# A change to a kernel

A Trainium2 kernel in Tile for eight cores. Each change is traced through the code before it is run; then its result is given, and at the end why.

## The inputs

From the reference program:

~~~python
kernel_name = 'mk_xattn_ffn_d2_seqx_r4_18616d'
~~~

The reference program's inputs, by name, type and shape, before any split over the cores:

~~~text
x: bfloat16 [32, 100, 256]
ctx_1024: bfloat16 [32, 361, 256]
L0_xattn_Wq: bfloat16 [256, 256]
L0_xattn_bq: bfloat16 [256]
L0_xattn_Wkv: bfloat16 [256, 512]
L0_xattn_bkv: bfloat16 [512]
L0_ffn_centroids: bfloat16 [8, 256]
L0_ffn_ln_g: bfloat16 [8, 256]
L0_ffn_ln_b: bfloat16 [8, 256]
L0_ffn_w1: bfloat16 [8, 1024, 256]
L0_ffn_b1: bfloat16 [8, 1024]
L0_ffn_w2: bfloat16 [8, 256, 1024]
L0_ffn_b2: bfloat16 [8, 256]
L1_xattn_Wq: bfloat16 [256, 256]
L1_xattn_bq: bfloat16 [256]
L1_xattn_Wk: bfloat16 [256, 256]
L1_xattn_bk: bfloat16 [256]
L1_xattn_Wv: bfloat16 [256, 256]
L1_xattn_bv: bfloat16 [256]
L1_xattn_Wo: bfloat16 [256, 256]
L1_xattn_bo: bfloat16 [256]
L1_xattn_g0: bfloat16 [256]
L1_xattn_b0: bfloat16 [256]
L1_xattn_g1: bfloat16 [256]
L1_xattn_b1: bfloat16 [256]
L1_ffn_Wg: bfloat16 [8, 256]
L1_ffn_W1: bfloat16 [8, 1024, 256]
L1_ffn_b1: bfloat16 [8, 1024]
L1_ffn_Wo: bfloat16 [256, 512]
L1_ffn_bo: bfloat16 [256]
~~~

## The kernel

This version passes the check below. Parts that the changes do not touch are left out, as marked.

~~~python
import concourse.bass as bass
import concourse.tile as tile
from concourse import mybir
F32 = mybir.dt.float32
BF = mybir.dt.bfloat16
ACT = mybir.ActivationFunctionType
ALU = mybir.AluOpType
AX = mybir.AxisListType
EPS = 1e-5
NB, LQ, LK, D = 4, 100, 361, 256
T = NB * LQ
LP = 368
KT = [(0, 120), (120, 120), (240, 121)]
GROUPS = [list(range(8))]
C0, C1 = 64, 128
def input_shard_spec():
    ax = ("core_a", "core_b", "hbm")
    return {
        "x": (ax, None, None),
        "ctx_1024": (ax, None, None),
        "L0_ffn_w1": (ax, None, None),
        "L0_ffn_w2": (ax, None, None),
        "L0_ffn_b1": (ax, None),
        "L0_ffn_ln_g": (ax, None),
        "L0_ffn_ln_b": (ax, None),
        "L1_ffn_W1": (ax, None, None),
        "L1_ffn_b1": (ax, None),
    }
def interleave(*gens):
    st = [[g, 0.0, float(c)] for g, c in gens]
    while st:
        s = min(st, key=lambda s: s[1] / s[2])
        try:
            s[1] += next(s[0]) or 1.0
        except StopIteration:
            st.remove(s)
def chain(*gens):
    for g in gens:
        yield from g
def kernel(tc: tile.TileContext, ins: dict, outs: list) -> None:
    nc = tc.nc
    ins = {k: v[tuple(slice(None) for _ in v.shape)] for k, v in ins.items()}
    from contextlib import ExitStack
    with ExitStack() as es:
        es.enter_context(nc.allow_low_precision(reason="bf16 matmul operands"))
        cp = es.enter_context(tc.sbuf_pool(name="const", bufs=1))
        wp = es.enter_context(tc.sbuf_pool(name="work", bufs=1))
        ps_sc = es.enter_context(tc.psum_pool(name="ps_sc", bufs=2))
        ps_av = es.enter_context(tc.psum_pool(name="ps_av", bufs=1))
        ps_h = es.enter_context(tc.psum_pool(name="ps_h", bufs=2))
        ps_yt = es.enter_context(tc.psum_pool(name="ps_yt", bufs=1))
        ps_mm = es.enter_context(tc.psum_pool(name="ps_mm", bufs=2))
        setup_es = ExitStack()
        sp = setup_es.enter_context(tc.sbuf_pool(name="setup", bufs=1))
        def sc_tile(shape, dt=F32):
            return ps_sc.tile(shape, dt, tag="sc", name="sc")
        def av_tile(shape, dt=F32):
            return ps_av.tile(shape, dt, tag="av", name="av")
        def h_tile(shape, dt=F32):
            return ps_h.tile(shape, dt, tag="h", name="h")
        def yt_tile(shape, dt=F32):
            return ps_yt.tile(shape, dt, tag="yt", name="yt")
        banks = {"mm": ps_mm, "h": ps_h, "yt": ps_yt, "sc": ps_sc, "av": ps_av}
        rot = {"list": ["mm", "h", "sc", "yt", "mm", "h", "sc", "av"], "i": 0}
        def mm_tile(shape, dt=F32):
            tag = rot["list"][rot["i"] % len(rot["list"])]
            rot["i"] += 1
            return banks[tag].tile(shape, dt, tag=tag, name=tag)
        def mmul(out, lhsT, rhs, start, stop, **kw):
            nc.tensor.matmul(out, lhsT=lhsT, rhs=rhs, start=start, stop=stop, **kw)
        V, A, G = nc.vector, nc.scalar, nc.gpsimd
        def cpy(eng, out, in_):
            if eng is A:
                A.copy(out=out, in_=in_)
            else:
                eng.tensor_copy(out=out, in_=in_)
        ident = cp.tile([128, 128], BF, name="ident")
# ... lines 78 to 80 left out
        neghalf = cp.tile([128, 2], F32, name="neghalf")
        G.memset(neghalf[:], -0.5)
        ident32 = cp.tile([128, 128], F32, name="ident32")
        V.tensor_copy(out=ident32[:], in_=ident[:])
        x_sb = sp.tile([100, NB, D], BF, name="x_sb")
        ws = cp.tile([128, 8, 2056], BF, name="ws", tag="w3A")
# ... lines 87 to 94 left out
        ctx_sb = sp.tile([128, NB, 3, D], BF, name="ctx_sb")
        def load_ctx(b):
            nc.sync.dma_start(
                out=ctx_sb[:120, b, :, :],
                in_=ins["ctx_1024"][b, 0:360, :].rearrange("(j p) d -> p j d", p=120))
        st1 = sp.tile([32, 128], BF, name="st1")
        V.memset(st1[:], 0.0)
        def rows(ap):
            return ap.flatten().rearrange("(r c) -> r c", c=128)
        A.dma_start(out=st1[2:4, :], in_=rows(ins["L0_ffn_ln_g"]))
        A.dma_start(out=st1[4:6, :], in_=rows(ins["L0_ffn_ln_b"]))
        A.dma_start(out=st1[6:14, :], in_=rows(ins["L0_ffn_b1"]))
        A.dma_start(out=st1[0:2, :], in_=rows(ins["L0_xattn_bq"]))
# ... lines 108 to 112 left out
        wq0 = sp.tile([128, 2, 256], BF, name="wq0")
        A.dma_start(out=wq0[:], in_=ins["L0_xattn_Wq"].rearrange("(k p) n -> p k n", p=128))
        wkv0 = sp.tile([128, 2, 512], BF, name="wkv0")
        A.dma_start(out=wkv0[:], in_=ins["L0_xattn_Wkv"].rearrange("(k p) n -> p k n", p=128))
        nc.sync.dma_start(out=w2n, in_=ins["L0_ffn_w2"].rearrange("o (k p) f -> p (o k) f", p=128))
        A.dma_start(out=st1[14:16, :], in_=rows(ins["L1_xattn_bq"]))
        A.dma_start(out=st1[16:24, :], in_=rows(ins["L1_ffn_b1"]))
        warm = cp.tile([128, 2], F32, name="warm")
        A.activation(out=warm[:], in_=neghalf[:], func=ACT.Exp)
# ... lines 122 to 124 left out
        def bcast(name, ap, n, pool=cp, eng=G):
            t = pool.tile([128, n], BF, name=name)
            eng.dma_start(out=t[:], in_=ap.flatten().rearrange("(o n) -> o n", o=1).broadcast_to([128, n]))
            return t
        bv0bc = bcast("bv0bc", ins["L0_xattn_bkv"][256:512], 256, sp, nc.sync)
        nat = sp.tile([128, 2, 1536], BF, name="nat")
# ... lines 131 to 136 left out
        cen = sp.tile([16, 256], BF, name="cen")
        G.dma_start(out=cen[0:8, :], in_=ins["L0_ffn_centroids"])
        G.dma_start(out=cen[8:16, :], in_=ins["L1_ffn_Wg"])
        b2p = cp.tile([128, 4, 256], BF, name="b2p")
# ... lines 141 to 152 left out
        m16 = cp.tile([128, 8], BF, name="m16")
# ... lines 154 to 158 left out
        m32 = cp.tile([128, 4], BF, name="m32")
# ... lines 160 to 164 left out
        m16x = sp.tile([128, 8, 200], BF, name="m16x")
        V.tensor_copy(out=m16x[:], in_=m16[:].unsqueeze(2).broadcast_to([128, 8, 200]))
        ones_bf = cp.tile([128, 128], BF, name="ones_bf")
        V.memset(ones_bf[:], 1.0)
        NEX = 8
        exs = [cp.tile([128, 428], BF, name="ex%d" % i) for i in range(NEX)]
        for t in exs:
            V.memset(t[:, 400:428], 0.0)
        ctxT = cp.tile([128, 2, NB * LP], BF, name="ctxT")
        V.memset(ctxT[:].rearrange("p k (b c) -> p k b c", c=LP)[:, :, :, LK:LP], 0.0)
        kT0 = cp.tile([128, 2, NB * LP], BF, name="kT0")
        V.memset(kT0[:].rearrange("p k (b c) -> p k b c", c=LP)[:, :, :, LK:LP], 0.0)
        kT1 = cp.tile([128, 2, NB * LP], BF, name="kT1")
        v1 = cp.tile([128, NB, 3, 8, 33], BF, name="v1")
        V.memset(kT1[:].rearrange("p k (b c) -> p k b c", c=LP)[:, :, :, LK:LP], 0.0)
        V.memset(v1[:, :, :, :, 32:33], 1.0)
        v0 = cp.tile([128, NB, 3, 16, 17], BF, name="v0")
        G.memset(v0[:, :, :, :, 16:17], 1.0)
        utri = cp.tile([128, 128], BF, name="utri")
        ex_n = [0]
        def next_ex():
            ex_n[0] += 1
            return exs[ex_n[0] % NEX]
        def ln_stats(src, name):
            st = wp.tile([100, 2, 6], F32, name=name + "_st", tag="st", bufs=3)
            mv = wp.tile([100, 2, 2], F32, name=name + "_mv", tag="mv", bufs=4)
            rs = wp.tile([100, 2], F32, name=name + "_rs", tag="rs", bufs=4)
            te = wp.tile([100, 2], F32, name=name + "_te", tag="te", bufs=4)
            for j in range(2):
                V.bn_stats(out=st[:, j, :], in_=src[:, j, :])
            for j in range(2):
                V.bn_aggr(out=mv[:, j, :], in_=st[:, j, :])
            G.tensor_scalar(out=te[:], in0=mv[:, :, 1], scalar1=EPS, scalar2=None, op0=ALU.add)
            G.tensor_tensor(out=rs[:], in0=te[:], in1=neghalf[:100, :], op=ALU.pow)
            return mv, rs, te
        def ln_apply(src, dst, mv, rs):
            for j in range(2):
                V.tensor_scalar(out=dst[:, j, :], in0=src[:, j, :], scalar1=mv[:, j, 0:1],
                                scalar2=rs[:, j:j + 1], op0=ALU.subtract, op1=ALU.mult)
        def to_cT(src, name, eng):
            dst = wp.tile([128, 2, 228], BF, name=name, tag="cT", bufs=2)
            G.memset(dst[:, :, 200:228], 0.0)
            p = mm_tile([128, 2, 200], BF)
            for k in range(2):
                for j in range(2):
                    nc.tensor.transpose(p[:, k, j * 100:(j + 1) * 100], src[:, j, k * 128:(k + 1) * 128],
                                        ident[:100, :100])
            cpy(eng, dst[:, :, 0:200], p[:])
            return dst
        def to_cT32(src, name, eng):
            dst = wp.tile([128, 2, 200], F32, name=name, tag="cT32", bufs=1)
            p = mm_tile([128, 2, 200], F32)
            for k in range(2):
                for j in range(2):
                    nc.tensor.transpose(p[:, k, j * 100:(j + 1) * 100], src[:, j, k * 128:(k + 1) * 128],
                                        ident32[:100, :100])
            cpy(eng, dst[:], p[:])
            return dst
        def act_t(name, h, dt=F32):
            return wp.tile([100, 2, D], dt, name="%s_%d" % (name, h), tag="%s_%d" % (name, h), bufs=1)
        x1, y0, y0T = [None, None], [None, None], [None, None]
        def ln0(h):
            xs = x_sb[:, 2 * h:2 * h + 2, :]
            mv, rs, _ = ln_stats(xs, "ln0")
            y0[h] = act_t("yb", h, BF)
            ln_apply(xs, y0[h], mv, rs)
        def add_bv0(h):
            x1[h] = act_t("xa", h)
            G.tensor_tensor(out=x1[h][:], in0=x_sb[:, 2 * h:2 * h + 2, :],
                            in1=bv0bc[:100, :].unsqueeze(1).broadcast_to([100, 2, D]), op=ALU.add)
        def ctx_tr(b, eng):
            for k in range(2):
                p = mm_tile([128, LK + 7], BF)
                for j, (o, n) in enumerate(KT):
                    nc.tensor.transpose(p[:, o:o + n], ctx_sb[:n, b, j, k * 128:(k + 1) * 128], ident[:n, :n])
                cpy(eng[k], ctxT[:, k, b * LP:b * LP + LK], p[:, :LK])
                yield 0.3
        def kproj(kT, w, off, b, eng):
            for m in range(2):
                p = mm_tile([128, LK])
                for k in range(2):
                    mmul(p[:], w[:, k, off + m * 128:off + (m + 1) * 128], ctxT[:, k, b * LP:b * LP + LK],
                         k == 0, k == 1)
                cpy(eng[m], kT[:, m, b * LP:b * LP + LK], p[:])
                yield 0.35
        def vproj(v, w, off, hd, b, eng):
            for j, (o, n) in enumerate(KT):
                p = mm_tile([128, 256])
                for k in range(2):
                    mmul(p[:], ctxT[:, k, b * LP + o:b * LP + o + 128], w[:, k, off:off + 256], k == 0, k == 1)
                cpy(eng[j], v[:n, b, j, :, 0:hd], p[:n, :].rearrange("p (h d) -> p h d", d=hd))
                yield 0.25
        def qproj0(h):
            y0T[h] = to_cT(y0[h], "y0T", V)
            out = []
            for m in range(2):
# ... lines 261 to 263 left out
                qT = wp.tile([128, 200], BF, name="qT", tag="qT", bufs=2)
                A.activation(out=qT[:], in_=p[:], func=ACT.Identity, bias=vecT[:, m:m + 1])
                q = wp.tile([128, 8, 200], BF, name="qbd", tag="qbd", bufs=3)
# ... lines 267 to 270 left out
        def att0(h, qbd):
            pend = []
            def av_part(av, m, g, ex):
                for i in range(4):
                    hh = m * 8 + g * 4 + i
                    for j, (o, n) in enumerate(KT):
                        mmul(av[:, hh, :], ex[j][:n, i * 100:i * 100 + 128], v0[:n, b, j, hh, :], j == 0, j == 2)
            for bb in range(2):
                b = 2 * h + bb
                av = av_tile([128, 16, 17])
                pend = None
                for m in range(2):
                    for g in range(2):
                        ex = []
                        for j, (o, n) in enumerate(KT):
                            p = sc_tile([128, 4, 100])
                            mmul(p[:], kT0[:, m, b * LP + o:b * LP + o + 128],
                                 qbd[m][:, g * 4:(g + 1) * 4, bb * 100:(bb + 1) * 100], True, True)
                            e = next_ex()
                            A.activation(out=e[:n, 0:400], in_=p[:n, :, :].rearrange("p h q -> p (h q)"),
                                         func=ACT.Exp, scale=0.25)
                            ex.append(e)
                            if j == 1 and pend is not None:
                                av_part(*pend)
                                pend = None
                            yield 0.3
                        pend = (av, m, g, ex)
                av_part(*pend)
                rc = wp.tile([100, 16], F32, name="rc0", tag="rc0", bufs=2)
                V.reciprocal(out=rc[:], in_=av[:100, :, 16])
                tmp = wp.tile([100, 16, 16], F32, name="tmp0", tag="tmp0", bufs=1)
                V.tensor_tensor(out=tmp[:], in0=av[:100, :, 0:16],
                                in1=rc[:].unsqueeze(2).broadcast_to([100, 16, 16]), op=ALU.mult)
                V.tensor_tensor(out=x1[h][:, bb, :], in0=x1[h][:, bb, :], in1=tmp[:].rearrange("p h d -> p (h d)"),
                                op=ALU.add)
                yield 0.3
        w1A = cp.tile([128, 8, 2056], BF, name="w1A")
        w2A = cp.tile([128, 8, 2048], BF, name="w2A")
        w3D = nc.dram_tensor("w3D", [128, 8, 2056], BF)[:, :, :]
        l1T = {nm: cp.tile([128, 2, 256], BF, name="t_" + nm) for nm in ("Wq", "Wk", "Wv", "Wo")}
        woT = cp.tile([128, 4, 256], BF, name="woT")
        cenT = cp.tile([128, 2, 16], F32, name="cenT")
        qvb = cp.tile([128, 256], F32, name="qvb")
        vecT = cp.tile([128, 24], F32, name="vecT")
        lnb = cp.tile([128, 2], BF, name="lnb")
        cc_es = ExitStack()
        cc = cc_es.enter_context(tc.collective(replica_groups=GROUPS, shared_outs=[w1A[:], w2A[:], w3D], sems=3))
        incs = []
        def bc(dst, src):
            incs.append(cc.remote_dma_broadcast_einops(dst, src, remote_sem=cc.sems[len(incs)],
                                                       repeat="R p f -> S p R f"))
        pool_es = ExitStack()
        pool_es.enter_context(tc.manual_schedule(engines={mybir.EngineType.Pool}))
        ln0(0)
        p = mm_tile([128, 32], BF)
        nc.tensor.transpose(p[:], st1[:32, :], ident[:32, :32])
        V.tensor_copy(out=vecT[:], in_=p[:, 0:24])
        V.tensor_copy(out=lnb[:], in_=vecT[:, 4:6])
        for k in range(2):
# ... lines 330 to 339 left out
        V.tensor_tensor(out=w1T[:, 2048:2056], in0=p[:], in1=vecT[:, 6:14], op=ALU.add)
        bc(w1A[:], w1T)
        for b in range(2):
            for _ in ctx_tr(b, (A, V)):
                pass
        qbd = [qproj0(0), None]
        for b in range(2):
            for _ in kproj(kT0, wkv0, 0, b, (A, V)):
                pass
            for _ in vproj(v0, wkv0, 256, 16, b, (A, V, A)):
                pass
            if b == 0:
                for h in range(2):
# ... lines 353 to 363 left out
        def setup2():
# ... lines 365 to 372 left out
            for i, dst in enumerate((w1A[:], w2A[:], w3D)):
                cc.wait_inc(cc.sems[i], incs[i], acquire=[dst])
            cc_es.close()
            for b in (2, 3):
                yield from ctx_tr(b, (V, V))
            qbd[1] = qproj0(1)
            yield 0.7
            for b in (2, 3):
# ... lines 381 to 403 left out
            V.tensor_tensor(out=qvb[:], in0=bq1bc[:], in1=bv1bc[:], op=ALU.add)
        interleave((att0(0, qbd[0]), 8.0), (setup2(), 13.0))
        rot.update(list=["mm"], i=0)
        setup_es.close()
        lp = es.enter_context(tc.sbuf_pool(name="late", bufs=1))
        w3A = cp.tile([128, 8, 2056], BF, name="w3A", tag="w3A")
        for e in range(8):
            nc.sync.dma_start(out=w3A[:, e, :], in_=w3D[:, e, :])
        PT0 = [lp.tile([128, 8, 228], BF, name="PT")]
        G.memset(PT0[0][:, :, 200:228], 0.0)
        m32x = lp.tile([128, 4, 200], BF, name="m32x")
        G.tensor_copy(out=m32x[:], in_=m32[:].unsqueeze(2).broadcast_to([128, 4, 200]))
        iota2 = lp.tile([128, C0, 2], BF, name="iota2")
        iota1 = lp.tile([128, 128, 8], BF, name="iota1")
        G.iota(iota1[:], pattern=[[1, 128], [0, 8]], base=1, channel_multiplier=0, allow_small_or_imprecise_dtypes=True)
        G.iota(iota2[:], pattern=[[1, C0], [0, 2]], base=1, channel_multiplier=0, allow_small_or_imprecise_dtypes=True)
        x2 = [None, None]
        def rank(oh):
            rk = mm_tile([128, 2, 8])
            mmul(rk[:, 0, :], utri[:100, :], oh[:, 0, :], True, True)
            mmul(rk[:, 1, :], utri[:100, :], oh[:, 1, :], True, False)
            mmul(rk[:, 1, :], ones_bf[:100, :], oh[:, 0, :], False, True)
            return rk
        def logits(src, col):
            p = mm_tile([128, 2, 8])
            for j in range(2):
                for k in range(2):
                    mmul(p[:100, j, :], src[:, k, j * 100:(j + 1) * 100], cenT[:, k, col:col + 8], k == 0, k == 1)
            return p
        def small(shape, dt, name, bufs=2):
            return wp.tile(shape, dt, name=name, tag=name, bufs=bufs)
        def ffn0(h):
            mv, rs, te = ln_stats(x1[h], "ln1")
            y1 = act_t("yf", h)
            ln_apply(x1[h], y1, mv, rs)
            r2 = small([100, 2], F32, "r2")
            G.tensor_tensor(out=r2[:], in0=mv[:, :, 1], in1=rs[:], op=ALU.mult)
            G.tensor_tensor(out=r2[:], in0=r2[:], in1=rs[:], op=ALU.mult)
            G.tensor_scalar(out=r2[:], in0=r2[:], scalar1=EPS, scalar2=None, op0=ALU.add)
            G.tensor_tensor(out=r2[:], in0=r2[:], in1=neghalf[:100, :], op=ALU.pow)
            yield 0.5
            yT = to_cT32(y1, "y1T", V)
            yield 0.5
            lg = logits(yT, 0)
            mx = small([100, 2], F32, "mx")
            V.tensor_reduce(out=mx[:], in_=lg[:100, :, :], axis=AX.X, op=ALU.max)
            oh = small([100, 2, 8], BF, "oh")
            V.tensor_tensor(out=oh[:], in0=lg[:100, :, :], in1=mx[:].unsqueeze(2).broadcast_to([100, 2, 8]),
                            op=ALU.is_equal)
            gate = small([100, 2], F32, "gate")
            A.activation(out=gate[:], in_=mx[:], func=ACT.Tanh, scale=0.5)
            yield 0.3
            rk = rank(oh)
            rm = small([100, 2, 8], BF, "rm")
            V.tensor_tensor(out=rm[:], in0=rk[:100, :, :], in1=oh[:], op=ALU.mult)
            P = lp.tile([100, 2, 4, C0, 2], BF, name="P0", tag="P")
            for j in range(2):
                V.tensor_tensor(out=P[:, j], in0=iota2[:100].unsqueeze(1).broadcast_to([100, 4, C0, 2]),
                                in1=rm[:, j, :].rearrange("p (r e) -> p r e", e=2).unsqueeze(2).broadcast_to([100, 4, C0, 2]),
                                op=ALU.is_equal)
            xh = act_t("yb", h, BF)
            for j in range(2):
                V.tensor_scalar(out=xh[:, j, :], in0=y1[:, j, :], scalar1=r2[:, j:j + 1], scalar2=None, op0=ALU.mult)
            V.tensor_scalar(out=gate[:], in0=gate[:], scalar1=0.5, scalar2=0.5, op0=ALU.mult, op1=ALU.add)
            G.tensor_tensor(out=x1[h][:], in0=x1[h][:], in1=y1[:], op=ALU.add)
            yield 0.3
            xg = lp.tile([128, 2, 8 * C0], BF, name="xg0", tag="xg")
            for m in range(2):
                p = mm_tile([128, 8 * C0])
                for j in range(2):
                    mmul(p[:], xh[:, j, m * 128:(m + 1) * 128], P[:, j].rearrange("p r c e -> p (r c e)"),
                         j == 0, j == 1)
                cpy((A, V)[m], xg[:, m, :].rearrange("p (r e c) -> p r c e", e=2, r=4),
                    p[:].rearrange("p (r c e) -> p r c e", e=2, r=4))
                yield 0.5
            p = mm_tile([128, 4, 200], BF)
            for pr in range(4):
                for j in range(2):
                    nc.tensor.transpose(p[:, pr, j * 100:(j + 1) * 100],
                                        P[:, j, pr].rearrange("p c e -> p (c e)"),
                                        ident[:100, :100])
            PT = PT0[0]
            V.tensor_copy(out=PT[:, 0:4, 0:200], in_=p[:])
            yield 0.4
            y2 = lp.tile([128, 4, 256], BF, name="y2", tag="z")
            hq = []
            def stage2(e, hT, yt):
                for m in range(2):
                    for fb in range(8):
                        mmul(yt[:, m, e % 4, :], w2A[:, e, fb * 256 + m * 128:fb * 256 + (m + 1) * 128],
                             hT[:, fb, :], fb == 0, fb == 7)
            def close4(q, yt):
                ys = lp.tile([128, 2, 2, C0, 2], BF, name="ys", tag="ys", bufs=2)
                for m in range(2):
                    cpy((A, V)[m], ys[:, m], yt[:, m].rearrange("p (r e) c -> p r c e", e=2))
                pt = mm_tile([128, 2, 256], BF)
                for pr in range(2):
                    for m in range(2):
                        nc.tensor.transpose(pt[:, pr, m * 128:(m + 1) * 128],
                                            ys[:, m, pr].rearrange("p c e -> p (c e)"), ident[:])
                V.tensor_tensor(out=y2[:, 2 * q:2 * q + 2, :], in0=pt[:], in1=b2p[:, 2 * q:2 * q + 2, :], op=ALU.add)
            prev = None
            yt = None
            for e in range(8):
                hp = h_tile([128, 8, C0])
                mmul(hp[:], ident[:], w1A[:, e, 2048:2056].unsqueeze(2).broadcast_to([128, 8, C0]), True, False,
                     skip_group_check=True)
                for fb in range(8):
                    for k in range(2):
                        mmul(hp[:, fb, :], w1A[:, e, k * 1024 + fb * 128:k * 1024 + (fb + 1) * 128],
                             xg[:, k, e * C0:(e + 1) * C0], False, fb == 7 and k == 1, skip_group_check=True)
                hT = lp.tile([128, 8, C0], BF, name="hT", tag="hT", bufs=3)
                if e % 2:
                    A.activation(out=hT[:], in_=hp[:], func=ACT.Relu)
                else:
                    V.tensor_scalar(out=hT[:], in0=hp[:], scalar1=0.0, scalar2=None, op0=ALU.max)
                yield 0.7
                if prev is not None:
                    if prev[0] % 4 == 0:
                        yt = yt_tile([128, 2, 4, C0])
                    stage2(prev[0], prev[1], yt)
                    yield 0.5
                    if prev[0] == 3:
                        close4(0, yt)
                        yield 0.4
                prev = (e, hT)
            stage2(7, prev[1], yt)
            close4(1, yt)
            yield 0.6
            x2[h] = act_t("xb", h)
            for j in range(2):
                p = mm_tile([128, 256])
                for pr in range(4):
                    mmul(p[:], PT[:, pr, j * 100:j * 100 + 128], y2[:, pr, :], pr == 0, pr == 3)
                V.scalar_tensor_tensor(out=x2[h][:, j, :], in0=p[:100, :], scalar=gate[:, j:j + 1],
                                       in1=x1[h][:, j, :], op0=ALU.mult, op1=ALU.add)
                yield 0.4
        def kv1(b, eng):
            yield from kproj(kT1, l1T["Wk"], 0, b, eng[0:2])
            yield from vproj(v1, l1T["Wv"], 0, 32, b, eng)
        x3, y3 = [None, None], [None, None]
        def att1(h):
            mv, rs, _ = ln_stats(x2[h], "ln2")
            yq = act_t("yb", h, BF)
            ln_apply(x2[h], yq, mv, rs)
            yield 0.5
            yqT = to_cT(yq, "yqT", V)
            yield 0.3
            qb = wp.tile([128, 2, 4, 200], BF, name="qbd1", tag="qbd", bufs=3)
            for m in range(2):
                p = mm_tile([128, 200])
                for k in range(2):
                    mmul(p[:], l1T["Wq"][:, k, m * 128:(m + 1) * 128], yqT[:, k, 0:200], k == 0, k == 1)
                qT = wp.tile([128, 200], BF, name="qT", tag="qT", bufs=2)
                A.activation(out=qT[:], in_=p[:], func=ACT.Identity, bias=vecT[:, 14 + m:15 + m])
                V.tensor_tensor(out=qb[:, m, :, :], in0=qT[:].unsqueeze(1).broadcast_to([128, 4, 200]),
                                in1=m32x[:], op=ALU.mult)
                yield 0.4
            O = act_t("xa", h)
            for j in range(2):
                p = mm_tile([128, 256])
                for k in range(2):
                    mmul(p[:], yqT[:, k, j * 100:j * 100 + 128], l1T["Wq"][:, k, :], k == 0, k == 1)
                V.tensor_tensor(out=O[:, j, :], in0=p[:100, :], in1=qvb[:100, :], op=ALU.add)
                yield 0.3
            for bb in range(2):
                b = 2 * h + bb
                av = av_tile([128, 8, 33])
                pend = None
                def av_part(m, ex):
                    for i in range(4):
                        hh = m * 4 + i
                        for j, (o, n) in enumerate(KT):
                            mmul(av[:, hh, :], ex[j][:n, i * 100:i * 100 + 128], v1[:n, b, j, hh, :], j == 0, j == 2)
                for m in range(2):
                    ex = []
                    for j, (o, n) in enumerate(KT):
                        p = sc_tile([128, 4, 100])
                        mmul(p[:], kT1[:, m, b * LP + o:b * LP + o + 128], qb[:, m, :, bb * 100:(bb + 1) * 100],
                             True, True)
                        e = next_ex()
                        A.activation(out=e[:n, 0:400], in_=p[:n, :, :].rearrange("p h q -> p (h q)"),
                                     func=ACT.Exp, scale=0.0625)
                        ex.append(e)
                        if j == 1 and pend is not None:
                            av_part(*pend)
                            pend = None
                        yield 0.35
                    pend = (m, ex)
                av_part(*pend)
                rc = small([100, 8], F32, "rc1")
                V.reciprocal(out=rc[:], in_=av[:100, :, 32])
                tmp = wp.tile([100, 8, 32], F32, name="tmp1", tag="tmp0", bufs=1)
                V.tensor_tensor(out=tmp[:], in0=av[:100, :, 0:32],
                                in1=rc[:].unsqueeze(2).broadcast_to([100, 8, 32]), op=ALU.mult)
                V.tensor_tensor(out=O[:, bb, :], in0=O[:, bb, :], in1=tmp[:].rearrange("p h d -> p (h d)"), op=ALU.add)
                yield 0.4
            def bc2(t):
                return t[:100, :].unsqueeze(1).broadcast_to([100, 2, D])
            mv, rs, _ = ln_stats(O, "ln3")
            On = act_t("yf", h)
            ln_apply(O, On, mv, rs)
            V.tensor_tensor(out=On[:], in0=On[:], in1=bc2(g0bc), op=ALU.mult)
            V.tensor_tensor(out=On[:], in0=On[:], in1=bc2(b0bc), op=ALU.add)
            Ob = act_t("yb", h, BF)
            A.copy(out=Ob[:], in_=On[:])
            yield 0.5
            OT = to_cT(Ob, "OT", V)
            yield 0.5
            O2 = act_t("xa", h)
            for j in range(2):
                p = mm_tile([128, 256])
                for k in range(2):
                    mmul(p[:], OT[:, k, j * 100:j * 100 + 128], l1T["Wo"][:, k, :], k == 0, k == 1)
                tmp = wp.tile([100, 256], F32, name="tmp2", tag="tmp0", bufs=1)
                V.tensor_tensor(out=tmp[:], in0=p[:100, :], in1=bo1bc[:100, :], op=ALU.add)
                V.scalar_tensor_tensor(out=O2[:, j, :], in0=tmp[:], scalar=0.0, in1=On[:, j, :],
                                       op0=ALU.max, op1=ALU.add)
                yield 0.4
            mv, rs, _ = ln_stats(O2, "ln4")
            x3[h] = act_t("yf", h)
            ln_apply(O2, x3[h], mv, rs)
            V.tensor_tensor(out=x3[h][:], in0=x3[h][:], in1=bc2(g1bc), op=ALU.mult)
            G.tensor_tensor(out=x2[h][:], in0=x2[h][:], in1=bc2(b1bc), op=ALU.add)
            V.tensor_tensor(out=x3[h][:], in0=x3[h][:], in1=x2[h][:], op=ALU.add)
            yield 0.4
        ob = cp.tile([100, NB, D], BF, name="ob")
        def ffn1(h):
            mv, rs, _ = ln_stats(x3[h], "ln5")
            y3 = act_t("xb", h)
            ln_apply(x3[h], y3, mv, rs)
            y3b = act_t("yb", h, BF)
            A.copy(out=y3b[:], in_=y3[:])
            yield 0.5
            yT = to_cT32(y3, "y3T", V)
            yield 0.5
            gl = logits(yT, 8)
            m8 = small([100, 2, 8], F32, "m8")
            for j in range(2):
                V.max(out=m8[:, j, :], in_=gl[:100, j, :])
            mk = small([100, 2, 8], BF, "mk")
            V.tensor_tensor(out=mk[:], in0=gl[:100, :, :], in1=m8[:, :, 1:2].broadcast_to([100, 2, 8]), op=ALU.is_ge)
            ee = small([100, 2, 8], F32, "ee")
            V.tensor_tensor(out=ee[:], in0=gl[:100, :, :], in1=m8[:, :, 0:1].broadcast_to([100, 2, 8]),
                            op=ALU.subtract)
            yield 0.2
            rk = rank(mk)
            A.activation(out=ee[:], in_=ee[:], func=ACT.Exp)
            rm = small([100, 2, 8], BF, "rm")
            V.tensor_tensor(out=rm[:], in0=rk[:100, :, :], in1=mk[:], op=ALU.mult)
            P = lp.tile([100, 2, C1, 8], BF, name="P1", tag="P")
            for j in range(2):
                V.tensor_tensor(out=P[:, j], in0=iota1[:100, 0:C1, :],
                                in1=rm[:, j, :].unsqueeze(1).broadcast_to([100, C1, 8]), op=ALU.is_equal)
            yield 0.2
            xg = lp.tile([128, 2, 8 * C1], BF, name="xg1", tag="xg")
            for nb in range(2):
                for m in range(2):
                    p = mm_tile([128, 512])
                    for j in range(2):
                        mmul(p[:], y3b[:, j, m * 128:(m + 1) * 128],
                             P[:, j, 64 * nb:64 * nb + 64, :].rearrange("p c e -> p (c e)"), j == 0, j == 1)
                    cpy((A, V)[m], xg[:, m, :].rearrange("p (e c) -> p c e", e=8)[:, 64 * nb:64 * nb + 64, :],
                        p[:].rearrange("p (c e) -> p c e", e=8))
                    yield 0.5
            ss = small([100, 2], F32, "ss")
            V.tensor_reduce(out=ss[:], in_=ee[:], axis=AX.X, op=ALU.add)
            G.tensor_tensor(out=ee[:], in0=ee[:], in1=mk[:], op=ALU.mult)
            s2 = small([100, 2], F32, "s2")
            V.tensor_reduce(out=s2[:], in_=ee[:], axis=AX.X, op=ALU.add)
            den = small([100, 2], F32, "den")
            V.scalar_tensor_tensor(out=den[:], in0=ss[:], scalar=1e-9, in1=s2[:], op0=ALU.mult, op1=ALU.add)
            V.reciprocal(out=den[:], in_=den[:])
            cs = small([100, 2], F32, "cs")
            V.tensor_tensor(out=cs[:], in0=s2[:], in1=den[:], op=ALU.mult)
            comb = small([100, 2, 8], BF, "comb")
            V.tensor_tensor(out=comb[:], in0=ee[:], in1=den[:].unsqueeze(2).broadcast_to([100, 2, 8]), op=ALU.mult)
            for j in range(2):
                V.tensor_tensor(out=P[:, j], in0=P[:, j], in1=comb[:, j, :].unsqueeze(1).broadcast_to([100, C1, 8]),
                                op=ALU.mult)
            yield 0.1
            for j in range(2):
                V.scalar_tensor_tensor(out=x3[h][:, j, :], in0=bofbc[:100, :], scalar=cs[:, j:j + 1],
                                       in1=x3[h][:, j, :], op0=ALU.mult, op1=ALU.add)
            z = lp.tile([128, 8, 256], BF, name="z", tag="z")
            PT = PT0[0]
            zt = [None]
            def stage2(e, g):
                if e % 2 == 0:
                    zt[0] = yt_tile([128, 2, 256])
                for hb in range(4):
                    mmul(zt[0][:, e % 2, :], g[:, hb, :], woT[:, hb, :], hb == 0, hb == 3)
                if e % 2 == 1:
                    cpy(A, z[:, e - 1:e + 1, :], zt[0][:])
            prev = None
            for e in range(8):
                sg = lp.tile([128, 4, C1], BF, name="sg", tag="sg", bufs=2)
                g = lp.tile([128, 4, C1], BF, name="g", tag="hT", bufs=3)
                for half in (1, 0):
                    hp = h_tile([128, 4, C1])
                    mmul(hp[:], ident[:], w3A[:, e, 2048 + 4 * half:2052 + 4 * half].unsqueeze(2).broadcast_to([128, 4, C1]),
                         True, False, skip_group_check=True)
                    for fb in range(4):
                        f = half * 4 + fb
                        for k in range(2):
                            mmul(hp[:, fb, :], w3A[:, e, k * 1024 + f * 128:k * 1024 + (f + 1) * 128],
                                 xg[:, k, e * C1:(e + 1) * C1], False, fb == 3 and k == 1, skip_group_check=True)
                    if half:
                        A.activation(out=sg[:], in_=hp[:], func=ACT.Tanh, scale=0.5)
                    else:
                        V.scalar_tensor_tensor(out=g[:], in0=sg[:], scalar=1.0, in1=hp[:], op0=ALU.add, op1=ALU.mult)
                    yield 0.7
                if e in (1, 2):
                    q = e - 1
                    p = mm_tile([128, 4, 200], BF)
                    for i in range(4):
                        for j in range(2):
                            nc.tensor.transpose(p[:, i, j * 100:(j + 1) * 100], P[:, j, :, 4 * q + i], ident[:100, :100])
                    V.tensor_copy(out=PT[:, 4 * q:4 * q + 4, 0:200], in_=p[:])
                    yield 0.4
                if prev is not None:
                    stage2(*prev)
                    yield 0.5
                prev = (e, g)
            stage2(*prev)
            yield 0.5
            for j in range(2):
                p = mm_tile([128, 256])
                for e in range(8):
                    mmul(p[:], PT[:, e, j * 100:j * 100 + 128], z[:, e, :], e == 0, e == 7)
                V.tensor_tensor(out=ob[:, 2 * h + j, :], in0=p[:100, :], in1=x3[h][:, j, :], op=ALU.add)
                yield 0.9
        interleave((att0(1, qbd[1]), 8.0), (ffn0(0), 15.0))
        interleave((ffn0(1), 15.0), (chain(kv1(0, (V, A, V)), kv1(1, (V, A, V)), att1(0)), 14.0))
        oD = nc.dram_tensor("oD", [100, 8, NB * D], BF)[:, :, :]
        out_es = ExitStack()
        cc = out_es.enter_context(tc.collective(replica_groups=GROUPS, shared_outs=[oD], sems=1))
        interleave((chain(kv1(2, (V, A, V)), kv1(3, (V, A, V)), att1(1)), 14.0), (ffn1(0), 19.0))
        for _ in ffn1(1):
            pass
        inc = cc.remote_dma_broadcast_einops(oD, ob[:].rearrange("p b d -> p (b d)"),
                                             remote_sem=cc.sems[0], repeat="R p f -> S p R f")
        cc.wait_inc(cc.sems[0], inc, acquire=[oD])
        out_es.close()
        for r in range(8):
            eng = nc.sync if r % 2 else nc.scalar
            eng.dma_start(out=outs[0][r * 4:(r + 1) * 4, :, :].rearrange("b q d -> q b d"),
                          in_=oD[:, r, :].rearrange("p (b d) -> p b d", b=NB))
        pool_es.close()
~~~

## The check

Each version is built for the chip and then run in the instruction-level simulator with its race detector on. The run must end, and the outputs must be finite and agree with the reference within bounds. A version can fail by a data race, a semaphore race, a deadlock, NaN or inf, wrong values, a read of memory that it has not written, or a refusal by the build. The simulator fills memory that was never written with NaN and refuses most reads of bytes that still belong to an earlier tile. Tile gives a tile its slot at its first write; tiles of one tag take their slots in the order in which the code first writes them, while other ready work may be reordered; a deadlock over slots is found when the kernel is built.

## Change 1, to the kernel above

~~~diff
--- before.py
+++ after.py
@@ -26,6 +26,14 @@
         "L1_ffn_W1": (ax, None, None),
         "L1_ffn_b1": (ax, None),
     }
+def timeline(*gens):
+    st = [[g, float(t0)] for g, t0 in gens]
+    while st:
+        s = min(st, key=lambda s: s[1])
+        try:
+            s[1] += next(s[0]) or 1.0
+        except StopIteration:
+            st.remove(s)
 def interleave(*gens):
     st = [[g, 0.0, float(c)] for g, c in gens]
     while st:
@@ -293,7 +301,7 @@
                             if j == 1 and pend is not None:
                                 av_part(*pend)
                                 pend = None
-                            yield 0.3
+                            yield 0.42
                         pend = (av, m, g, ex)
                 av_part(*pend)
                 rc = wp.tile([100, 16], F32, name="rc0", tag="rc0", bufs=2)
@@ -303,7 +311,7 @@
                                 in1=rc[:].unsqueeze(2).broadcast_to([100, 16, 16]), op=ALU.mult)
                 V.tensor_tensor(out=x1[h][:, bb, :], in0=x1[h][:, bb, :], in1=tmp[:].rearrange("p h d -> p (h d)"),
                                 op=ALU.add)
-                yield 0.3
+                yield 0.8
         w1A = cp.tile([128, 8, 2056], BF, name="w1A")
         w2A = cp.tile([128, 8, 2048], BF, name="w2A")
         w3D = nc.dram_tensor("w3D", [128, 8, 2056], BF)[:, :, :]
@@ -432,6 +440,7 @@
             return p
         def small(shape, dt, name, bufs=2):
             return wp.tile(shape, dt, name=name, tag=name, bufs=bufs)
+        busy = [False]
         def ffn0(h):
             mv, rs, te = ln_stats(x1[h], "ln1")
             y1 = act_t("yf", h)
@@ -441,9 +450,9 @@
             G.tensor_tensor(out=r2[:], in0=r2[:], in1=rs[:], op=ALU.mult)
             G.tensor_scalar(out=r2[:], in0=r2[:], scalar1=EPS, scalar2=None, op0=ALU.add)
             G.tensor_tensor(out=r2[:], in0=r2[:], in1=neghalf[:100, :], op=ALU.pow)
-            yield 0.5
+            yield 2.5
             yT = to_cT32(y1, "y1T", V)
-            yield 0.5
+            yield 1.2
             lg = logits(yT, 0)
             mx = small([100, 2], F32, "mx")
             V.tensor_reduce(out=mx[:], in_=lg[:100, :, :], axis=AX.X, op=ALU.max)
@@ -452,10 +461,13 @@
                             op=ALU.is_equal)
             gate = small([100, 2], F32, "gate")
             A.activation(out=gate[:], in_=mx[:], func=ACT.Tanh, scale=0.5)
-            yield 0.3
+            yield 1.0
             rk = rank(oh)
             rm = small([100, 2, 8], BF, "rm")
             V.tensor_tensor(out=rm[:], in0=rk[:100, :, :], in1=oh[:], op=ALU.mult)
+            while busy[0]:
+                yield 0.3
+            busy[0] = True
             P = lp.tile([100, 2, 4, C0, 2], BF, name="P0", tag="P")
             for j in range(2):
                 V.tensor_tensor(out=P[:, j], in0=iota2[:100].unsqueeze(1).broadcast_to([100, 4, C0, 2]),
@@ -466,7 +478,7 @@
                 V.tensor_scalar(out=xh[:, j, :], in0=y1[:, j, :], scalar1=r2[:, j:j + 1], scalar2=None, op0=ALU.mult)
             V.tensor_scalar(out=gate[:], in0=gate[:], scalar1=0.5, scalar2=0.5, op0=ALU.mult, op1=ALU.add)
             G.tensor_tensor(out=x1[h][:], in0=x1[h][:], in1=y1[:], op=ALU.add)
-            yield 0.3
+            yield 1.8
             xg = lp.tile([128, 2, 8 * C0], BF, name="xg0", tag="xg")
             for m in range(2):
                 p = mm_tile([128, 8 * C0])
@@ -475,7 +487,7 @@
                          j == 0, j == 1)
                 cpy((A, V)[m], xg[:, m, :].rearrange("p (r e c) -> p r c e", e=2, r=4),
                     p[:].rearrange("p (r c e) -> p r c e", e=2, r=4))
-                yield 0.5
+                yield 0.7
             p = mm_tile([128, 4, 200], BF)
             for pr in range(4):
                 for j in range(2):
@@ -484,7 +496,7 @@
                                         ident[:100, :100])
             PT = PT0[0]
             V.tensor_copy(out=PT[:, 0:4, 0:200], in_=p[:])
-            yield 0.4
+            yield 0.6
             y2 = lp.tile([128, 4, 256], BF, name="y2", tag="z")
             hq = []
             def stage2(e, hT, yt):
@@ -517,7 +529,7 @@
                     A.activation(out=hT[:], in_=hp[:], func=ACT.Relu)
                 else:
                     V.tensor_scalar(out=hT[:], in0=hp[:], scalar1=0.0, scalar2=None, op0=ALU.max)
-                yield 0.7
+                yield 0.6
                 if prev is not None:
                     if prev[0] % 4 == 0:
                         yt = yt_tile([128, 2, 4, C0])
@@ -525,11 +537,11 @@
                     yield 0.5
                     if prev[0] == 3:
                         close4(0, yt)
-                        yield 0.4
+                        yield 0.6
                 prev = (e, hT)
             stage2(7, prev[1], yt)
             close4(1, yt)
-            yield 0.6
+            yield 1.2
             x2[h] = act_t("xb", h)
             for j in range(2):
                 p = mm_tile([128, 256])
@@ -537,7 +549,8 @@
                     mmul(p[:], PT[:, pr, j * 100:j * 100 + 128], y2[:, pr, :], pr == 0, pr == 3)
                 V.scalar_tensor_tensor(out=x2[h][:, j, :], in0=p[:100, :], scalar=gate[:, j:j + 1],
                                        in1=x1[h][:, j, :], op0=ALU.mult, op1=ALU.add)
-                yield 0.4
+                yield 0.6
+            busy[0] = False
         def kv1(b, eng):
             yield from kproj(kT1, l1T["Wk"], 0, b, eng[0:2])
             yield from vproj(v1, l1T["Wv"], 0, 32, b, eng)
@@ -546,9 +559,9 @@
             mv, rs, _ = ln_stats(x2[h], "ln2")
             yq = act_t("yb", h, BF)
             ln_apply(x2[h], yq, mv, rs)
-            yield 0.5
+            yield 2.5
             yqT = to_cT(yq, "yqT", V)
-            yield 0.3
+            yield 0.8
             qb = wp.tile([128, 2, 4, 200], BF, name="qbd1", tag="qbd", bufs=3)
             for m in range(2):
                 p = mm_tile([128, 200])
@@ -558,14 +571,14 @@
                 A.activation(out=qT[:], in_=p[:], func=ACT.Identity, bias=vecT[:, 14 + m:15 + m])
                 V.tensor_tensor(out=qb[:, m, :, :], in0=qT[:].unsqueeze(1).broadcast_to([128, 4, 200]),
                                 in1=m32x[:], op=ALU.mult)
-                yield 0.4
+                yield 0.7
             O = act_t("xa", h)
             for j in range(2):
                 p = mm_tile([128, 256])
                 for k in range(2):
                     mmul(p[:], yqT[:, k, j * 100:j * 100 + 128], l1T["Wq"][:, k, :], k == 0, k == 1)
                 V.tensor_tensor(out=O[:, j, :], in0=p[:100, :], in1=qvb[:100, :], op=ALU.add)
-                yield 0.3
+                yield 0.4
             for bb in range(2):
                 b = 2 * h + bb
                 av = av_tile([128, 8, 33])
@@ -588,7 +601,7 @@
                         if j == 1 and pend is not None:
                             av_part(*pend)
                             pend = None
-                        yield 0.35
+                        yield 0.42
                     pend = (m, ex)
                 av_part(*pend)
                 rc = small([100, 8], F32, "rc1")
@@ -597,7 +610,7 @@
                 V.tensor_tensor(out=tmp[:], in0=av[:100, :, 0:32],
                                 in1=rc[:].unsqueeze(2).broadcast_to([100, 8, 32]), op=ALU.mult)
                 V.tensor_tensor(out=O[:, bb, :], in0=O[:, bb, :], in1=tmp[:].rearrange("p h d -> p (h d)"), op=ALU.add)
-                yield 0.4
+                yield 0.8
             def bc2(t):
                 return t[:100, :].unsqueeze(1).broadcast_to([100, 2, D])
             mv, rs, _ = ln_stats(O, "ln3")
@@ -607,9 +620,9 @@
             V.tensor_tensor(out=On[:], in0=On[:], in1=bc2(b0bc), op=ALU.add)
             Ob = act_t("yb", h, BF)
             A.copy(out=Ob[:], in_=On[:])
-            yield 0.5
+            yield 4.0
             OT = to_cT(Ob, "OT", V)
-            yield 0.5
+            yield 0.8
             O2 = act_t("xa", h)
             for j in range(2):
                 p = mm_tile([128, 256])
@@ -619,14 +632,14 @@
                 V.tensor_tensor(out=tmp[:], in0=p[:100, :], in1=bo1bc[:100, :], op=ALU.add)
                 V.scalar_tensor_tensor(out=O2[:, j, :], in0=tmp[:], scalar=0.0, in1=On[:, j, :],
                                        op0=ALU.max, op1=ALU.add)
-                yield 0.4
+                yield 0.8
             mv, rs, _ = ln_stats(O2, "ln4")
             x3[h] = act_t("yf", h)
             ln_apply(O2, x3[h], mv, rs)
             V.tensor_tensor(out=x3[h][:], in0=x3[h][:], in1=bc2(g1bc), op=ALU.mult)
             G.tensor_tensor(out=x2[h][:], in0=x2[h][:], in1=bc2(b1bc), op=ALU.add)
             V.tensor_tensor(out=x3[h][:], in0=x3[h][:], in1=x2[h][:], op=ALU.add)
-            yield 0.4
+            yield 4.5
         ob = cp.tile([100, NB, D], BF, name="ob")
         def ffn1(h):
             mv, rs, _ = ln_stats(x3[h], "ln5")
@@ -634,9 +647,9 @@
             ln_apply(x3[h], y3, mv, rs)
             y3b = act_t("yb", h, BF)
             A.copy(out=y3b[:], in_=y3[:])
-            yield 0.5
+            yield 3.0
             yT = to_cT32(y3, "y3T", V)
-            yield 0.5
+            yield 0.9
             gl = logits(yT, 8)
             m8 = small([100, 2, 8], F32, "m8")
             for j in range(2):
@@ -646,16 +659,19 @@
             ee = small([100, 2, 8], F32, "ee")
             V.tensor_tensor(out=ee[:], in0=gl[:100, :, :], in1=m8[:, :, 0:1].broadcast_to([100, 2, 8]),
                             op=ALU.subtract)
-            yield 0.2
+            yield 1.0
             rk = rank(mk)
             A.activation(out=ee[:], in_=ee[:], func=ACT.Exp)
             rm = small([100, 2, 8], BF, "rm")
             V.tensor_tensor(out=rm[:], in0=rk[:100, :, :], in1=mk[:], op=ALU.mult)
+            while busy[0]:
+                yield 0.3
+            busy[0] = True
             P = lp.tile([100, 2, C1, 8], BF, name="P1", tag="P")
             for j in range(2):
                 V.tensor_tensor(out=P[:, j], in0=iota1[:100, 0:C1, :],
                                 in1=rm[:, j, :].unsqueeze(1).broadcast_to([100, C1, 8]), op=ALU.is_equal)
-            yield 0.2
+            yield 2.0
             xg = lp.tile([128, 2, 8 * C1], BF, name="xg1", tag="xg")
             for nb in range(2):
                 for m in range(2):
@@ -665,7 +681,7 @@
                              P[:, j, 64 * nb:64 * nb + 64, :].rearrange("p c e -> p (c e)"), j == 0, j == 1)
                     cpy((A, V)[m], xg[:, m, :].rearrange("p (e c) -> p c e", e=8)[:, 64 * nb:64 * nb + 64, :],
                         p[:].rearrange("p (c e) -> p c e", e=8))
-                    yield 0.5
+                    yield 0.6
             ss = small([100, 2], F32, "ss")
             V.tensor_reduce(out=ss[:], in_=ee[:], axis=AX.X, op=ALU.add)
             G.tensor_tensor(out=ee[:], in0=ee[:], in1=mk[:], op=ALU.mult)
@@ -681,7 +697,7 @@
             for j in range(2):
                 V.tensor_tensor(out=P[:, j], in0=P[:, j], in1=comb[:, j, :].unsqueeze(1).broadcast_to([100, C1, 8]),
                                 op=ALU.mult)
-            yield 0.1
+            yield 0.5
             for j in range(2):
                 V.scalar_tensor_tensor(out=x3[h][:, j, :], in0=bofbc[:100, :], scalar=cs[:, j:j + 1],
                                        in1=x3[h][:, j, :], op0=ALU.mult, op1=ALU.add)
@@ -712,7 +728,7 @@
                         A.activation(out=sg[:], in_=hp[:], func=ACT.Tanh, scale=0.5)
                     else:
                         V.scalar_tensor_tensor(out=g[:], in0=sg[:], scalar=1.0, in1=hp[:], op0=ALU.add, op1=ALU.mult)
-                    yield 0.7
+                    yield 0.9
                 if e in (1, 2):
                     q = e - 1
                     p = mm_tile([128, 4, 200], BF)
@@ -733,14 +749,20 @@
                     mmul(p[:], PT[:, e, j * 100:j * 100 + 128], z[:, e, :], e == 0, e == 7)
                 V.tensor_tensor(out=ob[:, 2 * h + j, :], in0=p[:100, :], in1=x3[h][:, j, :], op=ALU.add)
                 yield 0.9
-        interleave((att0(1, qbd[1]), 8.0), (ffn0(0), 15.0))
-        interleave((ffn0(1), 15.0), (chain(kv1(0, (V, A, V)), kv1(1, (V, A, V)), att1(0)), 14.0))
+            busy[0] = False
         oD = nc.dram_tensor("oD", [100, 8, NB * D], BF)[:, :, :]
         out_es = ExitStack()
-        cc = out_es.enter_context(tc.collective(replica_groups=GROUPS, shared_outs=[oD], sems=1))
-        interleave((chain(kv1(2, (V, A, V)), kv1(3, (V, A, V)), att1(1)), 14.0), (ffn1(0), 19.0))
-        for _ in ffn1(1):
-            pass
+        def open_out():
+            yield 0.1
+            state["cc"] = out_es.enter_context(tc.collective(replica_groups=GROUPS, shared_outs=[oD], sems=1))
+        state = {}
+        e3 = (V, A, V)
+        timeline((chain(ffn0(0), att1(0), ffn1(0)), 0.0),
+                 (chain(att0(1, qbd[1]), ffn0(1), att1(1), ffn1(1)), 0.01),
+                 (chain(kv1(0, e3), kv1(1, e3)), 15.0),
+                 (chain(kv1(2, e3), kv1(3, e3)), 27.0),
+                 (open_out(), 60.0))
+        cc = state["cc"]
         inc = cc.remote_dma_broadcast_einops(oD, ob[:].rearrange("p b d -> p (b d)"),
                                              remote_sem=cc.sems[0], repeat="R p f -> S p R f")
         cc.wait_inc(cc.sems[0], inc, acquire=[oD])
~~~

### Trace

1. The hunks, in order.
   - `timeline` is a new Python merger keyed on accumulated time.
   - att0: yields become 0.42 and 0.8.
   - `busy = [False]` is added before ffn0.
   - ffn0: new yield values. A `while busy[0]` spin sits before tile `P0`, and `busy[0] = False` comes at the end. The lock spans tags P, xg, z, ys, hT, the shared `PT0[0]`, and PSUM tags h and yt.
   - att1: yield values only (sc, av, exs, qbd, cT, tmp0).
   - ffn1: yield values, the same spin before `P1`, and a release at the end.
   - Driver: three `interleave` calls and the last loop become one `timeline` of five generators, with `tc.collective` entered inside `open_out`.

   No engine instruction, operand or shape changes. Only the order in which the code writes instructions changes. qproj0 and setup2 are partly left out, but both finish before the new driver.

2. The code order must be computed. `s[1] += next(s[0]) or 1.0` means the text after `yield d` runs d later.
   - ffn0(0): 0, 2.5, 3.7, 4.7 (lock taken), 6.5 and 7.2 (xg), 7.9 (PT), 8.5 (experts). The expert loop costs 8×0.6 + 7×0.5 + 0.6 = 8.9, reaching 17.4. Then 18.6 and 19.2 write x2, and 19.8 releases.
   - att0(1) from 0.01: two batches of 12×0.42 + 0.8 = 5.84, ending at 11.69.
   - ffn0(1): 11.69, 14.19, 15.39, 16.39. It spins in steps of 0.3; at 19.69 the flag is still True and at 19.99 it is False. From there 1.8+1.4+0.6+8.9+1.2+1.2 = 15.1, so it releases at 35.09.
   - att1(0): 19.8, 22.3, 23.1 (qb), 24.5 (O), 25.3 (scores). Two batches of 6×0.42+0.8 = 3.32 reach 31.94. Then 35.94, 36.74, 38.34, 42.84.
   - att1(1): 35.09, 37.59, 38.39, 39.79, scores 40.59 to 47.23, then 51.23, 52.03, 53.63, 58.13.
   - ffn1(0): 42.84, 45.84, 46.74, 47.74 (lock free since 35.09), 49.74, 52.14, 52.64. The expert loop costs 16×0.9+2×0.4+7×0.5 = 18.7, reaching 71.34. Then 71.84, 72.74, and release at 73.64.
   - ffn1(1): 58.13, 61.13, 62.03, 63.03. It spins until 73.83, then runs alone.

3. Are `kT1` and `v1` written in the code before att1 reads them? kv1(0) and kv1(1) cost 2×0.35+3×0.25 = 1.45 each, so they occupy 15.0 to 17.9. att1(0) first reads `kT1[:, m, ...]` at 25.3. kv1(2) and kv1(3) occupy 27.0 to 29.9, and att1(1) reads batches 2 and 3 from 40.59. Both writers precede, so the tracker sees read-after-write. Their `ctxT` and `l1T` come from setup.

4. Could two attentions share the eight `exs`? These are plain const tiles, so the code order alone keeps their contents. A group's first buffer n is read after n+4 has been handed out; four foreign `next_ex` calls in between would reach n+8 and overwrite it, giving finite wrong values. The active windows are att0(1) 0.01–11.69, att1(0) 25.3–31.94 and att1(1) 40.59–47.23. They are disjoint, and att0(0) ended in the earlier `interleave`. With one user at a time, n+4 is the furthest, and 5 of 8 are live.

5. The same windows settle `av` (one slot, held over several yields), `sc`, `tmp0` and `rc1`. An av tile opened in one batch has its last read, the `V.tensor_tensor` into tmp, before the next batch's first matmul. No second av tile is opened in between.

6. PSUM tags h and yt: ffn0 keeps `yt` for four experts across yields, and ffn1 keeps `zt[0]` for two. yt has one slot, so an overlap would put a new tile between an old one's writes. The sections are 4.7–19.8, 19.99–35.09, 47.74–73.64 and 73.83 on. The flag is tested and set with no yield between, so two generators cannot both take it. Each holder releases only after its final `PT` and `z`/`y2` matmuls are written.

7. Shared `PT0[0]`: ffn0(1) writes it after 19.99, while the h=0 matmuls reading it stand at 18.6 and 19.2. ffn1 writes columns 4q for q=0,1 within its section, and reads 0..7 at its end. Columns 200:228 keep their memset zeros, which are never overwritten. The order is tracked write-after-read.

8. What lies outside the lock in an overlapping ffn0 or ffn1?
   - cT32, one slot: 2.5–3.7, 14.19–15.39, 45.84–46.74, 61.13–62.03.
   - mm is the only entry of `rot["list"]`, with two slots. Each mm tile (lg, rk, gl, p, pt) is filled and read before the next yield, the new spin included: `rm` consumes `rk` before `while busy[0]`.
   - gate has two slots. gate(0) lives to 19.2 and gate(1) is written at 15.39, so two are live.
   - rm(1), written at 16.39, waits through the spin until 19.99 in its own slot; no other `rm` is written then. In ffn1 ee, mk and rm likewise reach two at most.

9. cT and qbd. cT tiles: yqT(0) 22.3–24.9, OT(0) 35.94–37.54, yqT(1) 37.59–40.19, OT(1) from 51.23. Never more than two are live. qbd has three slots: att0(1)'s tiles finish by 11.69, the `qbd1` of h=0 spans 23.1–31.1, and that of h=1 starts at 38.39.

10. Pool runs under `manual_schedule`, so a Pool first-write that waits for a slot blocks later Pool work. In the new driver the Pool first-writers are te, rs (four slots each), r2 (two) and the cT memset. Each ln_stats result is used up within its own segment. r2(0) is read at 4.7, and r2(1) appears at 11.69 in another slot. At every allocation in the new driver the displaced tile has no later access in code order, so there the code order itself is a schedule that completes, Pool order included.

11. The h-indexed tags xa, yb, xb, yf have one slot per half, and each half is one sequential chain. x1[1] is complete at the end of att0(1), before ffn0(1) reads it at 11.69. x2[0] is set at 18.6 and 19.2, before att1(0) at 19.8; x3[0] is set at 38.34, before 42.84. `act_t("xb", h)` for y3 follows the last read of x2[h] in att1.

12. `open_out`: it first runs at 60.0, yields 0.1, and enters the collective at 60.1. `state` is bound before `timeline` runs, and `cc = state["cc"]` follows the loop, which ends only when all generators stop. oD's broadcast, `wait_inc` and reads stay after it in their old order, with one semaphore and one increment. How entering a collective is lowered is not printed, but no access to oD precedes it.

13. Can a spin run for ever in Python? The holder is always in the other chain and advances without waiting on the spinner, at finite yields, so the flag falls at 19.8, 35.09 and 73.64.

14. Weighing. No slot, bank, read order or semaphore gave a failure. The riskiest new access is the `exs` rotation under merged chains, closed by the scores windows 25.3–31.94 and 40.59–47.23. Next is `yt`, closed by `busy[0] = True` directly after its test. The forecast is that the version passes, with slight doubt for the left-out lines and the moved collective entry.

Verdict before the run: it passes the check (chance of passing: 90 in 100).

### Result

The version passed the check.

## Why change 1 passed

A near version deadlocked:

~~~text
concourse.bass_interp.DeadlockException: Deadlock detected!
Tile mm_2468 (needed by I-2469, InstMatmult from kernel.py::78) is waiting for a slot of tag 'mm' (without tag= or offset=, a tile's tag is its name) of pool 'ps_mm' (bufs=2); all of that tag's slots are held by mm_2442, mm_2451.
Tile xg1_2441 (needed by I-2445, InstTensorCopy from kernel.py::82) is waiting for a slot of tag 'xg' of pool 'late' (bufs=1); all of that tag's slots are held by xg1_2219.
Tile h_2535 (needed by I-2536, InstMatmult from kernel.py::78) is waiting for a slot of tag 'h' (without tag= or offset=, a tile's tag is its name) of pool 'ps_h' (bufs=2); all of that tag's slots are held by h_2511, h_2524.
[cut]
~~~

From that version to this one:

~~~diff
--- before.py
+++ after.py
@@ -441,4 +441,5 @@
         def small(shape, dt, name, bufs=2):
             return wp.tile(shape, dt, name=name, tag=name, bufs=bufs)
+        busy = [False]
         def ffn0(h):
             mv, rs, te = ln_stats(x1[h], "ln1")
@@ -465,4 +466,7 @@
             rm = small([100, 2, 8], BF, "rm")
             V.tensor_tensor(out=rm[:], in0=rk[:100, :, :], in1=oh[:], op=ALU.mult)
+            while busy[0]:
+                yield 0.3
+            busy[0] = True
             P = lp.tile([100, 2, 4, C0, 2], BF, name="P0", tag="P")
             for j in range(2):
@@ -547,4 +551,5 @@
                                        in1=x1[h][:, j, :], op0=ALU.mult, op1=ALU.add)
                 yield 0.6
+            busy[0] = False
         def kv1(b, eng):
             yield from kproj(kT1, l1T["Wk"], 0, b, eng[0:2])
@@ -660,4 +665,7 @@
             rm = small([100, 2, 8], BF, "rm")
             V.tensor_tensor(out=rm[:], in0=rk[:100, :, :], in1=mk[:], op=ALU.mult)
+            while busy[0]:
+                yield 0.3
+            busy[0] = True
             P = lp.tile([100, 2, C1, 8], BF, name="P1", tag="P")
             for j in range(2):
@@ -742,4 +750,5 @@
                 V.tensor_tensor(out=ob[:, 2 * h + j, :], in0=p[:100, :], in1=x3[h][:, j, :], op=ALU.add)
                 yield 0.9
+            busy[0] = False
         oD = nc.dram_tensor("oD", [100, 8, NB * D], BF)[:, :, :]
         out_es = ExitStack()
~~~

Most exposed is the one-slot tag `xg` when both halves reach `ffn1`. Recounted without the lock, `ffn0(1)` would end at 31.49 instead of 35.09. `ffn1(1)` would then write `xg` first at 61.43, while `ffn1(0)` still reads its own `xg` in the expert loop until 69.94.

The near run shows that case. `xg1_2441` waits for the slot held by `xg1_2219`, and its copy I-2445 is stuck. `mm_2442` and `mm_2451` fill `ps_mm`, likely two gather results, each awaiting its copy into `xg1_2441`, so `mm_2468` cannot start. `h_2535` waits too; the reads that would free `xg1_2219` likely stand behind these in code order. The message does not name that last link.

The rule, from the check's text and the message, is that tiles of one tag take slots in code order. A new tile placed before an older tile's last read can therefore close a cycle.

`while busy[0]:` followed by `busy[0] = True`, with no yield between, keeps `ffn1(1)` out of the section until 73.83. The release at 73.64 comes after the last `PT` and `z` matmuls of `ffn1(0)`.

On a chip. No chip run of this version is shown, and a pass in the simulator leaves that open.

The trace in hindsight. The forecast was right. Step 6 decided it: sections 47.74–73.64 and 73.83 onward do not overlap, with the flag tested and set in one go. It named `h` and `yt`, while step 1 put `xg` under the same lock; the near run jammed on `xg`, `mm` and `h`.

Step 9 is false in "spans 23.1–31.1": the last score matmul reading `qb` is written at 30.72, and 31.14 is the closing `av_part`. The slot finding stands. Step 5 is false in saying that the attention windows settle `tmp0`: `tmp2` shares that tag and is written outside them, at 36.74 and 37.54 and at 52.03 and 52.83. Each `tmp2` is written and read with no yield between, so that slot is safe too.

The other times recount correctly. Step 3's setup operands rested partly on left-out lines. The pass settles the doubt about entering the collective inside `open_out`, in the simulator.

To carry over. When two generators sharing one-slot tags are merged by a time table, compute where each tile's first write falls against the older tile's last read, and check that any lock covers that whole span.
